# Moving the ReLU output sums from VectorE reductions into ScalarE accumulator outputs, with in-place PSUM results and reworked tail synchronisation

A Trainium2 kernel in raw Bass, reviewed for correctness before it was run.

## The reference

~~~python
import numpy as np
import jax
import jax.numpy as jnp
def _softmax(x, axis=-1):
    return jax.nn.softmax(x, axis=axis)
def _gelu(x):
    return jax.nn.gelu(x, approximate=True)
def _silu(x):
    return jax.nn.silu(x)
def _sigmoid(x):
    return jax.nn.sigmoid(x)
def _layernorm(x, axis=-1, eps=1e-05):
    m = jnp.mean(x, axis=axis, keepdims=True)
    v = jnp.var(x, axis=axis, keepdims=True)
    return (x - m) / jnp.sqrt(v + eps)
def _scatter_add(tgt, idx, src, axis=0):
    return tgt.at[idx].add(src)
def _segment_sum(src, seg, n):
    return jax.ops.segment_sum(src, seg, n)
kernel_name = 'mk_rec_standalone_d1_rec_r8_745814'
def setup_inputs(seed: int=0):
    np.random.seed(seed)
    _w = jnp.asarray
    def _rec_inputs():
        import jax
        import jax.numpy as jnp
        _rk = jax.random.key(seed)
        r_x0 = -0.000292821 + 1.00034 * jax.random.normal(jax.random.fold_in(_rk, 1), (512, 32, 64), jnp.float32)
        return r_x0
    r_x0 = _rec_inputs()
    def _L0_rec_setup():
        import jax, jax.numpy as jnp
        import numpy as np
        B, M, D = (256, 32, 64)
        SIZES = (128, 128, 128)
        def _cin(x0, Ws, bs):
            h = x0
            outs = []
            n = len(Ws)
            for i in range(n):
                H = h.shape[1]
                Wk = Ws[i].reshape(Ws[i].shape[0], H, M)
                xk = jax.nn.relu(jnp.einsum('bhd,bmd,ohm->bod', h, x0, Wk) + bs[i][None, :, None])
                if i != n - 1:
                    half = xk.shape[1] // 2
                    outs.append(xk[:, :half])
                    h = xk[:, half:]
                else:
                    outs.append(xk)
            return jnp.concatenate([o.sum(axis=-1) for o in outs], axis=1)
        key = jax.random.key(seed)
        ks = jax.random.split(key, 7)
        x0 = jax.random.normal(ks[0], (B, M, D), dtype=jnp.float32)
        inp = {'x0': x0}
        prev = M
        for i, s in enumerate(SIZES):
            inp[f'W{i + 1}'] = jax.random.normal(ks[1 + 2 * i], (s, prev * M), dtype=jnp.float32) * 0.05
            inp[f'b{i + 1}'] = jnp.zeros((s,), dtype=jnp.float32)
            prev = s // 2 if i != len(SIZES) - 1 else s
        return inp
    _L0_rec_all = _L0_rec_setup()
    _L0_rec_in = {k: v for k, v in _L0_rec_all.items() if k in ('W1', 'b1', 'W2', 'b2', 'W3', 'b3')}
    del _L0_rec_all
    return {'r_x0': r_x0, 'L0_rec_W1': _L0_rec_in['W1'], 'L0_rec_b1': _L0_rec_in['b1'], 'L0_rec_W2': _L0_rec_in['W2'], 'L0_rec_b2': _L0_rec_in['b2'], 'L0_rec_W3': _L0_rec_in['W3'], 'L0_rec_b3': _L0_rec_in['b3']}
def reference(r_x0, L0_rec_W1, L0_rec_b1, L0_rec_W2, L0_rec_b2, L0_rec_W3, L0_rec_b3):
    import jax
    import jax.numpy as jnp
    def _L0_rec_ref(x0, W1, b1, W2, b2, W3, b3):
        import jax, jax.numpy as jnp
        import numpy as np
        B, M, D = (256, 32, 64)
        SIZES = (128, 128, 128)
        def _cin(x0, Ws, bs):
            h = x0
            outs = []
            n = len(Ws)
            for i in range(n):
                H = h.shape[1]
                Wk = Ws[i].reshape(Ws[i].shape[0], H, M)
                xk = jax.nn.relu(jnp.einsum('bhd,bmd,ohm->bod', h, x0, Wk) + bs[i][None, :, None])
                if i != n - 1:
                    half = xk.shape[1] // 2
                    outs.append(xk[:, :half])
                    h = xk[:, half:]
                else:
                    outs.append(xk)
            return jnp.concatenate([o.sum(axis=-1) for o in outs], axis=1)
        return _cin(x0, (W1, W2, W3), (b1, b2, b3))
    y = _L0_rec_ref(r_x0, L0_rec_W1, L0_rec_b1, L0_rec_W2, L0_rec_b2, L0_rec_W3, L0_rec_b3)
    return y
_drawn_inputs = setup_inputs
def setup_inputs(seed=0):
    import zlib
    import numpy as np
    out = dict(_drawn_inputs(seed))
    spreads = {'L0_rec_b1': (0.0, 0.34), 'L0_rec_b2': (0.0, 0.398), 'L0_rec_b3': (0.0, 0.358)}
    factors = {}
    for name, (base, spread) in spreads.items():
        noise = np.random.default_rng([zlib.crc32(name.encode()), seed]).standard_normal(out[name].shape)
        drawn = base * np.exp(spread * noise) if base else spread * noise
        out[name] = jnp.asarray(drawn.astype(out[name].dtype))
    for name, factor in factors.items():
        out[name] = (out[name] * factor).astype(out[name].dtype)
    return out
~~~

## The kernel before

This version passed the check below.

~~~python
import concourse.bass as bass
from concourse import mybir
from contextlib import ExitStack
import numpy as np
B, M, D = 512, 32, 64
HID, OUT = 64, 128
TOK = B * D
T = 512
BT = T // D
TILES = TOK // T
BLK = 32
NB = 128 // BLK
XC = M // NB
ROWS = 128 + XC
G = 4
Q = 4
MIXED = 2
PARTS = {1: 2, 2: 1}
HEADS = 2
WARM = 4
XSLOTS, PSLOTS, HSLOTS, LSLOTS = 4, 4, 4, 3
BANKS = 2
BLOCKS = B // 128
def x_rows():
    n = np.arange(ROWS)
    return (n % BLK + XC * (n // BLK)) % M
def shift_rows():
    p = np.arange(128)[:, None]
    return p % BLK, x_rows()[p + np.arange(XC)[None, :]]
def live(t):
    return 0 <= t < TILES
def kind(i, layer, q):
    if layer == 0:
        return "plain" if i < HEADS else "pool"
    return ("vector", "pool", "mixed" if PARTS[layer] else "plain", "pool")[q]
def parts(i, layer, q):
    k = kind(i, layer, q)
    return slice(G, G) if k == "plain" else slice(G - PARTS[layer], G) if k == "mixed" else slice(0, G)
def chunk_order(layer):
    whole = [G * MIXED + c for c in range(G - PARTS[layer])]
    return [c for c in range(G * Q) if c not in whole] + whole
ORDER = {layer: chunk_order(layer) for layer in (1, 2)}
NP = {layer: G * (Q - 1) + PARTS[layer] for layer in (1, 2)}
def spread_by_act(t):
    return t == 0
GROUPS = [(i, layer, q) for i in range(TILES + 2) for layer in range(3) if live(i - layer)
          for q in range(Q if layer else 1)]
def numbered(*kinds):
    return {g: n for n, g in enumerate(g for g in GROUPS if kind(*g) in kinds)}
POOL_NO, VECTOR_NO, PLAIN_NO = numbered("pool", "mixed"), numbered("vector"), numbered("plain", "mixed")
SPLIT_NO, SLOT_NO = numbered("pool", "vector", "mixed"), numbered("pool", "plain", "mixed")
SPLITS, SLOTTED = list(SPLIT_NO), list(SLOT_NO)
LAYER_NO = {u: n for n, u in enumerate((i, layer) for i in range(TILES + 2) for layer in range(3) if live(i - layer))}
LAYERS = list(LAYER_NO)
USE_NO = {u: n for n, u in enumerate((i, layer, lay) for i in range(TILES + 2) for layer in range(3) if live(i - layer)
                                     for lay in range(2 if layer else 1))}
USES = list(USE_NO)
def cin_kernel(nc, xrows, xdup, w1, w1t, w2, w3, bias, ident_in, out):
    f32, f32r = mybir.dt.float32, mybir.dt.float32r
    ALU, ACT, AX = mybir.AluOpType, mybir.ActivationFunctionType, mybir.AxisListType
    ctx = ExitStack()
    with ctx:
        def sb(name, shape, dt=f32):
            return ctx.enter_context(nc.sbuf_tensor(name, shape, dt))
        def ps(name, shape):
            return ctx.enter_context(nc.psum_tensor(name, shape, f32))
        def sem(name):
            return ctx.enter_context(nc.semaphore(name))
        W5 = sb("W5", [128, OUT])
        W1H, W1L = sb("W1H", [128, G, OUT], f32r), sb("W1L", [128, G, OUT], f32r)
        WF = {n: sb(f"WF{n}", [128, G * Q - NP[n], OUT]) for n in (1, 2)}
        WH = {n: sb(f"WH{n}", [128, NP[n], OUT], f32r) for n in (1, 2)}
        WL = {n: sb(f"WL{n}", [128, NP[n], OUT], f32r) for n in (1, 2)}
        bias_sb = sb("bias_sb", [128, 3])
        ident = sb("ident", [128, 128])
        X = sb("X", [128, XSLOTS, XC, T])
        XD = sb("XD", [128, T])
        H = [sb("H2", [128, 2, T]), sb("H3", [128, 2, T])]
        ZN = sb("ZN", [128, T])
        ZS = sb("ZS", [128, PSLOTS, G, T])
        ZH = sb("ZH", [128, HSLOTS, G, T], f32r)
        ZL = sb("ZL", [128, LSLOTS, G, T], f32r)
        R12 = sb("R12", [128, T])
        R3 = sb("R3", [128, T])
        S12 = sb("S12", [128, B + BT])
        S3 = sb("S3", [128, B])
        W1 = X[:, 2, 0, :].rearrange("p (g o) -> p g o", g=G)
        W1T = X[:, 2, 1, :].rearrange("p (g o) -> p g o", g=G)
        staged = X[:, 3, :, :].rearrange("p j (g o) -> p (j g) o", g=G)
        WS = {1: staged[:, 0:NP[1], :], 2: staged[:, NP[1]:NP[1] + NP[2], :]}
        OUTS = X[:, 0, 0:2, :].rearrange("p a (b c) -> p (a b) c", b=2)
        ACC = [ps(f"ACC{n}", [128, T]) for n in range(BANKS)]
        HP = [ps(f"HP{n}", [128, T]) for n in range(BANKS)]
        ZP = ps("ZP", [128, G, T])
        TR = [ZP[:, n, :] for n in range(BLOCKS)]
        w1_loaded, w5_loaded = sem("w1_loaded"), sem("w5_loaded")
        ws_loaded = [sem("ws_loaded2"), sem("ws_loaded3")]
        wf_loaded = [sem("wf_loaded2"), sem("wf_loaded3")]
        bias_loaded, ident_loaded = sem("bias_loaded"), sem("ident_loaded")
        w1_summed, w1_high, w1_low = sem("w1_summed"), sem("w1_high"), sem("w1_low")
        w_high, w_low = sem("w_high"), sem("w_low")
        cleared, blank = sem("cleared"), sem("blank")
        x_head = [sem(f"x_head{n}") for n in range(HEADS)]
        x_loaded = [sem(f"x_loaded{n}") for n in range(XSLOTS)]
        xd_loaded = sem("xd_loaded")
        lay0_loaded = [sem("lay0_loaded2"), sem("lay0_loaded3")]
        lay1_loaded = [sem("lay1_loaded2"), sem("lay1_loaded3")]
        operand_copied = sem("operand_copied")
        narrow_ready, narrow_used = sem("narrow_ready"), sem("narrow_used")
        product_ready, vector_ready = sem("product_ready"), sem("vector_ready")
        plain_used = sem("plain_used")
        high_ready, high_used = sem("high_ready"), sem("high_used")
        low_by_pool, low_by_dve, low_used = sem("low_by_pool"), sem("low_by_dve"), sem("low_used")
        hidden_done = [sem("hidden_done2"), sem("hidden_done3")]
        relu_done = [sem(f"relu_done{n}") for n in range(3)]
        sums12, sums3 = sem("sums12"), sem("sums3")
        tr_done, tr12_done = sem("tr_done"), sem("tr12_done")
        outs_ready, out12_ready, stored = sem("outs_ready"), sem("out12_ready"), sem("stored")
        block = ctx.enter_context(nc.Block())
        def wait_low(engine, g):
            if kind(*g) == "vector":
                engine.wait_ge(low_by_dve, VECTOR_NO[g] + 1)
            else:
                engine.wait_ge(low_by_pool, POOL_NO[g] + 1)
        def wait_relu(engine, i, layer):
            engine.wait_ge(relu_done[layer], i - layer + 1)
        def spread_hidden(engine, t, layer):
            engine.wait_ge(hidden_done[layer], t + 1)
            lay0, lay1 = H[layer][:, 0, :], H[layer][:, 1, :]
            src = HID if layer == 0 else 0
            rows = lay0[src:src + HID, :]
            engine.dma_start(lay0[HID - src:2 * HID - src, :], rows).then_inc(lay0_loaded[layer], 16)
            engine.dma_start(lay1[BLK:BLK + HID, :], rows).then_inc(lay1_loaded[layer], 16)
            engine.dma_start(lay1[0:BLK, :], rows[BLK:HID, :]).then_inc(lay1_loaded[layer], 16)
            engine.dma_start(lay1[128 - BLK:128, :], rows[0:BLK, :]).then_inc(lay1_loaded[layer], 16)
        @block.sync
        def _(sp):
            def load_x(t):
                src = bass.AP(xrows.tensor, t * ROWS * T, [[T, 128], [1, XC * T]])
                to = X[:, t % XSLOTS, :, :].rearrange("p j t -> p (j t)")
                sp.dma_start(to, src).then_inc(x_loaded[t % XSLOTS], 16)
            def load_x_half(t, half):
                src = bass.AP(xrows.tensor, (t * ROWS + G * half) * T, [[T, 128], [1, G * T]])
                to = X[:, t, G * half:G * half + G, :].rearrange("p j t -> p (j t)")
                sp.dma_start(to, src).then_inc(x_loaded[t] if half else x_head[t], 16)
            def load_xd(t):
                if t >= 1:
                    sp.wait_ge(operand_copied, USE_NO[t - 1, 0, 0] + 1)
                sp.dma_start(XD[:, :], xdup[t, :, :]).then_inc(xd_loaded, 16)
            def load_weights(w, wd):
                n = NP[w + 1]
                sp.dma_start(WS[w + 1], wd[:, 0:n, :]).then_inc(ws_loaded[w], 16)
                sp.dma_start(WF[w + 1][:, :, :], wd[:, n:G * Q, :]).then_inc(wf_loaded[w], 16)
            load_xd(0)
            load_x_half(0, 0)
            sp.dma_start(W1, w1[:, 0:G, :]).then_inc(w1_loaded, 16)
            sp.dma_start(W1T, w1t).then_inc(w1_loaded, 16)
            sp.dma_start(W5[:, :], w1[:, G, :]).then_inc(w5_loaded, 16)
            load_x_half(0, 1)
            sp.dma_start(bias_sb[:, :], bias).then_inc(bias_loaded, 16)
            load_xd(1)
            load_x_half(1, 0)
            load_weights(0, w2)
            load_x_half(1, 1)
            load_weights(1, w3)
            sp.dma_start(ident[:, :], ident_in).then_inc(ident_loaded, 16)
            for i in range(TILES + 2):
                t = i + 1
                if live(t) and t >= HEADS:
                    load_xd(t)
                    if t == 2:
                        sp.wait_ge(w1_low, 1)
                        sp.wait_ge(plain_used, HEADS)
                    if t == 3:
                        sp.wait_ge(w_low, 2)
                    if t >= XSLOTS:
                        sp.wait_ge(product_ready, SLOT_NO[t - XSLOTS + 2, 2, Q - 1] + 1)
                    load_x(t)
                if live(i) and not spread_by_act(i):
                    spread_hidden(sp, i, 0)
                if live(i - 1) and not spread_by_act(i - 1):
                    spread_hidden(sp, i - 1, 1)
            for n in range(BLOCKS - 1):
                sp.wait_ge(outs_ready, n + 1)
                sp.dma_start(out[128 * n:128 * n + 128, :], OUTS[:, n, :]).then_inc(stored, 16)
            last = BLOCKS - 1
            sp.wait_ge(out12_ready, 1)
            sp.dma_start(out[128 * last:B, 0:OUT], OUTS[:, last, 0:OUT]).then_inc(stored, 16)
            sp.wait_ge(outs_ready, BLOCKS)
            sp.dma_start(out[128 * last:B, OUT:2 * OUT], OUTS[:, last, OUT:2 * OUT]).then_inc(stored, 16)
            sp.wait_ge(stored, 16 * (BLOCKS + 1))
        @block.vector
        def _(dve):
            nc.vector.memset(S12[HID:2 * HID, 0:BT], 0.0).then_inc(cleared, 1)
            nc.vector.memset(S12[0:HID, B:B + BT], 0.0).then_inc(cleared, 1)
            def sum_w1():
                dve.wait_ge(w1_loaded, 32)
                w = W1[:, 1:G, :]
                nc.vector.tensor_tensor(w, w, W1T[:, 1:G, :], ALU.add).then_inc(w1_summed, 1)
            def low_w1():
                dve.wait_ge(w1_high, 1)
                nc.vector.tensor_tensor(W1L[:, :, :], W1, W1H[:, :, :], ALU.subtract).then_inc(w1_low, 1)
            def low_weights(w):
                dve.wait_ge(w_high, w + 1)
                nc.vector.tensor_tensor(WL[w + 1][:, :, :], WS[w + 1], WH[w + 1][:, :, :], ALU.subtract).then_inc(w_low, 1)
            def product(i, layer, q):
                g = i, layer, q
                t, u = i - layer, USE_NO[i, layer, q // 2]
                dve.wait_ge(operand_copied, u + 1)
                if layer == 0:
                    if i < HEADS:
                        dve.wait_ge(x_head[i], 16)
                    else:
                        dve.wait_ge(x_loaded[i % XSLOTS], 16 * (i // XSLOTS + 1))
                p, c = HP[u % BANKS][:, :].ap
                h = bass.AP(HP[u % BANKS][:, :].tensor, HP[u % BANKS][:, :].offset, [list(p), [0, G], list(c)])
                x = X[:, t % XSLOTS, G * (q % 2):G * (q % 2) + G, :]
                if kind(*g) == "vector":
                    if VECTOR_NO[g] >= 1:
                        dve.wait_ge(low_by_dve, VECTOR_NO[g])
                    nc.vector.tensor_tensor(ZP[:, :, :], h, x, ALU.mult).then_inc(vector_ready, 1)
                    return
                m = SLOT_NO[g]
                if m >= PSLOTS:
                    before = SLOTTED[m - PSLOTS]
                    if kind(*before) != "pool":
                        dve.wait_ge(plain_used, PLAIN_NO[before] + 1)
                    if kind(*before) != "plain":
                        dve.wait_ge(low_by_pool, POOL_NO[before] + 1)
                nc.vector.tensor_tensor(ZS[:, m % PSLOTS, :, :], h, x, ALU.mult).then_inc(product_ready, 1)
            def narrow(i):
                u = USE_NO[i, 0, 0]
                if i < HEADS:
                    dve.wait_ge(x_loaded[i], 16)
                if i >= 1:
                    dve.wait_ge(narrow_used, i)
                nc.vector.tensor_tensor(ZN[:, :], HP[u % BANKS][:, :], X[:, i % XSLOTS, G, :],
                                        ALU.mult).then_inc(narrow_ready, 1)
            def low(i, layer, q):
                n = SPLIT_NO[i, layer, q]
                if n >= LSLOTS:
                    dve.wait_ge(low_used, n - LSLOTS + 1)
                dve.wait_ge(high_ready, n + 1)
                nc.vector.tensor_tensor(ZL[:, n % LSLOTS, :, :], ZP[:, :, :], ZH[:, n % HSLOTS, :, :],
                                        ALU.subtract).then_inc(low_by_dve, 1)
            def sum12(i):
                lo, hi = (0 if live(i) else HID), (2 * HID if live(i - 1) else HID)
                if live(i):
                    dve.wait_ge(relu_done[0], i + 1)
                if live(i - 1):
                    dve.wait_ge(relu_done[1], i)
                nc.vector.reduce_sum(S12[lo:hi, BT * i:BT * i + BT],
                                     R12[lo:hi, :].rearrange("p (b d) -> p b d", d=D), AX.X).then_inc(sums12, 1)
            def sum3(t):
                dve.wait_ge(relu_done[2], t + 1)
                nc.vector.reduce_sum(S3[:, BT * t:BT * t + BT],
                                     R3[:, :].rearrange("p (b d) -> p b d", d=D), AX.X).then_inc(sums3, 1)
            def gather12(n):
                if n < BLOCKS - 1:
                    dve.wait_ge(tr_done, n + 1)
                else:
                    dve.wait_ge(tr12_done, BLOCKS)
                tr, o = TR[n], OUTS[:, n, :]
                nc.vector.tensor_copy(o[:, 0:HID], tr[:, 0:HID])
                last = nc.vector.tensor_copy(o[:, HID:2 * HID], tr[:, OUT + HID:2 * OUT])
                if n == BLOCKS - 1:
                    last.then_inc(out12_ready, 1)
            def gather3(n):
                dve.wait_ge(tr_done, n + 1)
                nc.vector.tensor_copy(OUTS[:, n, OUT:2 * OUT], TR[n][:, 2 * OUT:3 * OUT]).then_inc(outs_ready, 1)
            for i in range(TILES + 3):
                if live(i):
                    product(i, 0, 0)
                    if i == 0:
                        sum_w1()
                    narrow(i)
                if i == 1:
                    low_w1()
                if i == 2:
                    low_weights(1)
                if live(i - 1):
                    product(i, 1, 0)
                    if i == 1:
                        low_weights(0)
                    product(i, 1, 1)
                    if i == 1:
                        low(i, 1, 0)
                    product(i, 1, 2)
                if 0 <= i - 1 <= TILES:
                    sum12(i - 1)
                if live(i - 1):
                    if i > 1:
                        low(i, 1, 0)
                    product(i, 1, 3)
                if live(i - 2):
                    product(i, 2, 0)
                    product(i, 2, 1)
                    product(i, 2, 2)
                    if live(i - 3):
                        sum3(i - 3)
                    low(i, 2, 0)
                    product(i, 2, 3)
            for n in range(BLOCKS - 1):
                gather12(n)
                gather3(n)
            gather12(BLOCKS - 1)
            sum3(TILES - 1)
            gather3(BLOCKS - 1)
        @block.gpsimd
        def _(pool):
            nc.gpsimd.memset(R3[:, :], 0.0).then_inc(blank, 1)
            for g in POOL_NO:
                n, m = SPLIT_NO[g], SLOT_NO[g]
                if n >= LSLOTS:
                    pool.wait_ge(low_used, n - LSLOTS + 1)
                pool.wait_ge(high_ready, n + 1)
                c = parts(*g)
                nc.gpsimd.tensor_tensor(ZL[:, n % LSLOTS, c, :], ZS[:, m % PSLOTS, c, :], ZH[:, n % HSLOTS, c, :],
                                        ALU.subtract).then_inc(low_by_pool, 1)
        @block.scalar
        def _(act):
            def wait_use(u):
                i, layer, lay = USES[u]
                if layer == 0:
                    act.wait_ge(narrow_ready, i + 1)
                else:
                    act.wait_ge(product_ready, SLOT_NO[i, layer, 2 * lay + 1] + 1)
            def copy_operand(i, layer, lay):
                u, t = USE_NO[i, layer, lay], i - layer
                if layer == 0:
                    act.wait_ge(xd_loaded, 16 * (t + 1))
                    src = XD[:, :]
                else:
                    if lay == 0:
                        act.wait_ge(lay0_loaded[layer - 1], 16 * (t + 1))
                    else:
                        act.wait_ge(lay1_loaded[layer - 1], 48 * (t + 1))
                    src = H[layer - 1][:, lay, :]
                if u >= BANKS:
                    wait_use(u - BANKS)
                nc.scalar.activation(HP[u % BANKS][:, :], src, ACT.Copy).then_inc(operand_copied, 1)
            def high(i, layer, q):
                g = i, layer, q
                if kind(*g) == "plain":
                    return
                n = SPLIT_NO[g]
                if n >= HSLOTS:
                    act.wait_ge(high_used, n - HSLOTS + 1)
                    wait_low(act, SPLITS[n - HSLOTS])
                c = parts(*g)
                if kind(*g) == "vector":
                    act.wait_ge(vector_ready, VECTOR_NO[g] + 1)
                    src = ZP[:, c, :]
                else:
                    act.wait_ge(product_ready, SLOT_NO[g] + 1)
                    src = ZS[:, SLOT_NO[g] % PSLOTS, c, :]
                nc.scalar.activation(ZH[:, n % HSLOTS, c, :], src, ACT.Copy).then_inc(high_ready, 1)
            def relu(t, layer):
                acc = ACC[LAYER_NO[t + layer, layer] % BANKS]
                if layer == 0 and t < HEADS:
                    act.wait_ge(narrow_used, t + 1)
                else:
                    act.wait_ge(low_used, SPLIT_NO[t + layer, layer, Q - 1 if layer else 0] + 1)
                b = bias_sb[:, layer:layer + 1]
                if layer == 2:
                    if t >= 1:
                        act.wait_ge(sums3, t)
                    nc.scalar.activation(R3[:, :], acc[:, :], ACT.Relu, bias=b).then_inc(relu_done[2], 1)
                    return
                hid, rest = (slice(HID, 2 * HID), slice(0, HID))[::1 if layer == 0 else -1]
                if t >= 1:
                    act.wait_ge(operand_copied, USE_NO[t + layer, layer + 1, 1] + 1)
                nc.scalar.activation(H[layer][hid, 0, :], acc[hid, :], ACT.Relu,
                                     bias=b[hid, :]).then_inc(hidden_done[layer], 1)
                if spread_by_act(t):
                    spread_hidden(act, t, layer)
                if t + layer >= 1:
                    act.wait_ge(sums12, t + layer)
                nc.scalar.activation(R12[rest, :], acc[rest, :], ACT.Relu,
                                     bias=b[rest, :]).then_inc(relu_done[layer], 1)
            def high_w1():
                act.wait_ge(w1_summed, 1)
                nc.scalar.activation(W1H[:, :, :], W1, ACT.Copy).then_inc(w1_high, 1)
            def high_weights(w):
                act.wait_ge(ws_loaded[w], 16)
                nc.scalar.activation(WH[w + 1][:, :, :], WS[w + 1], ACT.Copy).then_inc(w_high, 1)
            copy_operand(0, 0, 0)
            for i in range(TILES + 2):
                if live(i - 1):
                    copy_operand(i, 1, 1)
                if live(i):
                    high(i, 0, 0)
                if live(i - 2):
                    relu(i - 2, 1)
                if live(i - 1):
                    high(i, 1, 0)
                if live(i - 2):
                    copy_operand(i, 2, 0)
                if live(i - 1):
                    high(i, 1, 1)
                if i == TILES + 1:
                    copy_operand(i, 2, 1)
                    high(i, 2, 0)
                if live(i - 3):
                    relu(i - 3, 2)
                if live(i - 1):
                    high(i, 1, 2)
                if live(i - 2) and i <= TILES:
                    copy_operand(i, 2, 1)
                if live(i - 1):
                    high(i, 1, 3)
                if i == 0:
                    high_w1()
                    act.wait_ge(bias_loaded, 16)
                    copy_operand(1, 0, 0)
                if live(i):
                    relu(i, 0)
                if live(i - 2) and i <= TILES:
                    high(i, 2, 0)
                if live(i + 1) and i >= 1:
                    copy_operand(i + 1, 0, 0)
                if live(i - 2):
                    high(i, 2, 1)
                if live(i):
                    copy_operand(i + 1, 1, 0)
                if i < 2:
                    high_weights(i)
                if live(i - 2):
                    high(i, 2, 2)
                    high(i, 2, 3)
            relu(TILES - 1, 2)
        @block.tensor
        def _(pe):
            def wait_bank(i, layer):
                n = LAYER_NO[i, layer]
                if n >= BANKS:
                    wait_relu(pe, *LAYERS[n - BANKS])
                return ACC[n % BANKS][:, :]
            def plain(g, acc, w, chunks, first):
                pe.wait_ge(product_ready, SLOT_NO[g] + 1)
                m = SLOT_NO[g]
                for n, c in enumerate(chunks):
                    last = nc.tensor.matmul(acc, w[:, n, :], ZS[:, m % PSLOTS, c, :], start=(first and n == 0), stop=False)
                last.then_inc(plain_used, 1)
            def split_high(g, acc, wh, wl, first):
                n, chunks = SPLIT_NO[g], range(G)[parts(*g)]
                pe.wait_ge(high_ready, n + 1)
                for k, c in enumerate(chunks):
                    nc.tensor.matmul(acc, wl[:, k, :], ZH[:, n % HSLOTS, c, :], start=(first and k == 0), stop=False)
                for k, c in enumerate(chunks):
                    last = nc.tensor.matmul(acc, wh[:, k, :], ZH[:, n % HSLOTS, c, :], start=False, stop=False)
                last.then_inc(high_used, 1)
            def split_low(g, acc, wh, end):
                n, chunks = SPLIT_NO[g], range(G)[parts(*g)]
                wait_low(pe, g)
                for k, c in enumerate(chunks):
                    last = nc.tensor.matmul(acc, wh[:, k, :], ZL[:, n % LSLOTS, c, :],
                                            start=False, stop=(end and k == len(chunks) - 1))
                last.then_inc(low_used, 1)
            def narrow(i, acc, end):
                pe.wait_ge(narrow_ready, i + 1)
                nc.tensor.matmul(acc, W5[:, :], ZN[:, :], start=False, stop=end).then_inc(narrow_used, 1)
            def layer1(i):
                g, acc = (i, 0, 0), wait_bank(i, 0)
                if i == 0:
                    pe.wait_ge(w1_summed, 1)
                    pe.wait_ge(w5_loaded, 16)
                if i == HEADS:
                    pe.wait_ge(w1_low, 1)
                if kind(*g) == "plain":
                    plain(g, acc, W1, range(G), True)
                    narrow(i, acc, True)
                else:
                    split_high(g, acc, W1H, W1L, True)
                    narrow(i, acc, False)
                    split_low(g, acc, W1H, True)
            def group(i, layer, q, acc):
                g = i, layer, q
                if kind(*g) in ("plain", "mixed"):
                    plain(g, acc, WF[layer], range(parts(*g).start), False)
                if kind(*g) != "plain":
                    k = ORDER[layer].index(G * q + parts(*g).start)
                    wh, wl = WH[layer][:, k:k + G, :], WL[layer][:, k:k + G, :]
                    split_high(g, acc, wh, wl, q == 0)
                    split_low(g, acc, wh, q == Q - 1)
            def turn12(n):
                a = 128 * n
                nc.tensor.transpose(TR[n][:, 0:OUT], S12[:, a:a + 128], ident[:, :])
                nc.tensor.transpose(TR[n][:, OUT:2 * OUT], S12[:, a + BT:a + BT + 128],
                                    ident[:, :]).then_inc(tr12_done, 1)
            def turn3(n):
                a = 128 * n
                nc.tensor.transpose(TR[n][:, 2 * OUT:3 * OUT], S3[:, a:a + 128], ident[:, :]).then_inc(tr_done, 1)
            def keep_warm(acc, count):
                for _ in range(count):
                    nc.tensor.matmul(acc, R3[:, 0:OUT], R3[:, :], start=True, stop=True)
            pe.wait_ge(blank, 1)
            keep_warm(ACC[0][:, :], WARM)
            for i in range(TILES + 2):
                if live(i):
                    layer1(i)
                for layer in (1, 2):
                    if not live(i - layer):
                        continue
                    acc = wait_bank(i, layer)
                    if i == 1:
                        keep_warm(acc, WARM)
                    if i == layer:
                        pe.wait_ge(wf_loaded[layer - 1], 16)
                        pe.wait_ge(w_low, layer)
                    for q in range(Q):
                        if i == TILES + 1 and q == Q - 1:
                            pe.wait_ge(cleared, 2)
                            pe.wait_ge(ident_loaded, 16)
                            pe.wait_ge(sums12, TILES + 1)
                            pe.wait_ge(sums3, 128 * (BLOCKS - 1) // BT)
                            for n in range(BLOCKS - 1):
                                turn12(n)
                                turn3(n)
                            turn12(BLOCKS - 1)
                        group(i, layer, q, acc)
            pe.wait_ge(sums3, TILES)
            turn3(BLOCKS - 1)
def kernel(**inputs):
    import concourse.bacc as bacc
    from concourse.bass_utils import run_bass_kernel_spmd
    f = {k: np.asarray(v) for k, v in inputs.items()}
    hrow, xrow = shift_rows()
    x = f["r_x0"].reshape(TILES, BT, M, D).transpose(0, 2, 1, 3).reshape(TILES, M, T)
    xdup = np.concatenate([x] * NB, axis=1)
    w = f["L0_rec_W1"].reshape(OUT, M, M)
    w1 = w[:, hrow, xrow[:, :G + 1]].transpose(1, 2, 0)
    w1t = w[:, xrow[:, :G], hrow].transpose(1, 2, 0)
    upper_first = np.r_[HID:OUT, 0:HID]
    def arranged(w, order, chunks):
        w = w.reshape(OUT, HID, M)[order]
        half = (np.arange(128) // BLK)[:, None] % 2
        lays = [w[:, BLK * ((half + lay) % 2) + hrow, xrow] for lay in (0, 1)]
        return np.concatenate(lays, axis=2).transpose(1, 2, 0)[:, chunks]
    arrays = {
        "xrows": x[:, x_rows()], "xdup": xdup, "w1": w1, "w1t": w1t,
        "w2": arranged(f["L0_rec_W2"], upper_first, ORDER[1]),
        "w3": arranged(f["L0_rec_W3"], np.arange(OUT), ORDER[2]),
        "bias": np.stack([f["L0_rec_b1"], f["L0_rec_b2"][upper_first], f["L0_rec_b3"]], axis=1),
        "ident": np.eye(128, dtype=x.dtype),
    }
    arrays = {"in_" + k: np.ascontiguousarray(v) for k, v in arrays.items()}
    nc = bacc.Bacc("TRN2", target_bir_lowering=False, num_devices=1)
    args = [nc.dram_tensor(k, v.shape, mybir.dt.from_np(v.dtype), kind="ExternalInput").ap() for k, v in arrays.items()]
    args.append(nc.dram_tensor("out", (B, 2 * OUT), mybir.dt.float32, kind="ExternalOutput").ap())
    cin_kernel(nc, *args)
    return run_bass_kernel_spmd(nc, [arrays], core_ids=[0]).results[0]["out"]
~~~

## The change

The change takes the per-batch sum over the embedding dimension off VectorE. Each ReLU over summed rows becomes eight ScalarE activations of 64 columns. Each of these writes its result back into its own PSUM columns and puts the row sum straight into one column of `S12` or `S3` through `accum_out`. The staging tiles `R12` and `R3` and the semaphores `sums12` and `sums3` go away, a zeroed `BLANK` tile feeds the warm-up matmuls, and TensorE takes its tail ordering from `relu_done` and `out12_ready`.

~~~diff
--- before.py
+++ after.py
@@ -79,10 +79,9 @@
         ZN = sb("ZN", [128, T])
         ZS = sb("ZS", [128, PSLOTS, G, T])
         ZH = sb("ZH", [128, HSLOTS, G, T], f32r)
         ZL = sb("ZL", [128, LSLOTS, G, T], f32r)
-        R12 = sb("R12", [128, T])
-        R3 = sb("R3", [128, T])
+        BLANK = sb("BLANK", [128, T])
         S12 = sb("S12", [128, B + BT])
         S3 = sb("S3", [128, B])
         W1 = X[:, 2, 0, :].rearrange("p (g o) -> p g o", g=G)
         W1T = X[:, 2, 1, :].rearrange("p (g o) -> p g o", g=G)
@@ -112,9 +111,8 @@
         high_ready, high_used = sem("high_ready"), sem("high_used")
         low_by_pool, low_by_dve, low_used = sem("low_by_pool"), sem("low_by_dve"), sem("low_used")
         hidden_done = [sem("hidden_done2"), sem("hidden_done3")]
         relu_done = [sem(f"relu_done{n}") for n in range(3)]
-        sums12, sums3 = sem("sums12"), sem("sums3")
         tr_done, tr12_done = sem("tr_done"), sem("tr12_done")
         outs_ready, out12_ready, stored = sem("outs_ready"), sem("out12_ready"), sem("stored")
         block = ctx.enter_context(nc.Block())
         def wait_low(engine, g):
@@ -242,20 +240,8 @@
                     dve.wait_ge(low_used, n - LSLOTS + 1)
                 dve.wait_ge(high_ready, n + 1)
                 nc.vector.tensor_tensor(ZL[:, n % LSLOTS, :, :], ZP[:, :, :], ZH[:, n % HSLOTS, :, :],
                                         ALU.subtract).then_inc(low_by_dve, 1)
-            def sum12(i):
-                lo, hi = (0 if live(i) else HID), (2 * HID if live(i - 1) else HID)
-                if live(i):
-                    dve.wait_ge(relu_done[0], i + 1)
-                if live(i - 1):
-                    dve.wait_ge(relu_done[1], i)
-                nc.vector.reduce_sum(S12[lo:hi, BT * i:BT * i + BT],
-                                     R12[lo:hi, :].rearrange("p (b d) -> p b d", d=D), AX.X).then_inc(sums12, 1)
-            def sum3(t):
-                dve.wait_ge(relu_done[2], t + 1)
-                nc.vector.reduce_sum(S3[:, BT * t:BT * t + BT],
-                                     R3[:, :].rearrange("p (b d) -> p b d", d=D), AX.X).then_inc(sums3, 1)
             def gather12(n):
                 if n < BLOCKS - 1:
                     dve.wait_ge(tr_done, n + 1)
                 else:
@@ -285,31 +271,26 @@
                     product(i, 1, 1)
                     if i == 1:
                         low(i, 1, 0)
                     product(i, 1, 2)
-                if 0 <= i - 1 <= TILES:
-                    sum12(i - 1)
                 if live(i - 1):
                     if i > 1:
                         low(i, 1, 0)
                     product(i, 1, 3)
                 if live(i - 2):
                     product(i, 2, 0)
                     product(i, 2, 1)
                     product(i, 2, 2)
-                    if live(i - 3):
-                        sum3(i - 3)
                     low(i, 2, 0)
                     product(i, 2, 3)
             for n in range(BLOCKS - 1):
                 gather12(n)
                 gather3(n)
             gather12(BLOCKS - 1)
-            sum3(TILES - 1)
             gather3(BLOCKS - 1)
         @block.gpsimd
         def _(pool):
-            nc.gpsimd.memset(R3[:, :], 0.0).then_inc(blank, 1)
+            nc.gpsimd.memset(BLANK[:, :], 0.0).then_inc(blank, 1)
             for g in POOL_NO:
                 n, m = SPLIT_NO[g], SLOT_NO[g]
                 if n >= LSLOTS:
                     pool.wait_ge(low_used, n - LSLOTS + 1)
@@ -354,31 +335,32 @@
                 else:
                     act.wait_ge(product_ready, SLOT_NO[g] + 1)
                     src = ZS[:, SLOT_NO[g] % PSLOTS, c, :]
                 nc.scalar.activation(ZH[:, n % HSLOTS, c, :], src, ACT.Copy).then_inc(high_ready, 1)
+            def relu_sums(acc, rows, b, to, t, done):
+                for n in range(BT):
+                    d = slice(D * n, D * n + D)
+                    last = nc.scalar.activation(acc[rows, d], acc[rows, d], ACT.Relu, bias=b[rows, :],
+                                                accum_out=to[rows, BT * t + n:BT * t + n + 1])
+                last.then_inc(done, 1)
             def relu(t, layer):
                 acc = ACC[LAYER_NO[t + layer, layer] % BANKS]
                 if layer == 0 and t < HEADS:
                     act.wait_ge(narrow_used, t + 1)
                 else:
                     act.wait_ge(low_used, SPLIT_NO[t + layer, layer, Q - 1 if layer else 0] + 1)
                 b = bias_sb[:, layer:layer + 1]
                 if layer == 2:
-                    if t >= 1:
-                        act.wait_ge(sums3, t)
-                    nc.scalar.activation(R3[:, :], acc[:, :], ACT.Relu, bias=b).then_inc(relu_done[2], 1)
+                    relu_sums(acc, slice(0, 2 * HID), b, S3, t, relu_done[2])
                     return
                 hid, rest = (slice(HID, 2 * HID), slice(0, HID))[::1 if layer == 0 else -1]
                 if t >= 1:
                     act.wait_ge(operand_copied, USE_NO[t + layer, layer + 1, 1] + 1)
                 nc.scalar.activation(H[layer][hid, 0, :], acc[hid, :], ACT.Relu,
                                      bias=b[hid, :]).then_inc(hidden_done[layer], 1)
                 if spread_by_act(t):
                     spread_hidden(act, t, layer)
-                if t + layer >= 1:
-                    act.wait_ge(sums12, t + layer)
-                nc.scalar.activation(R12[rest, :], acc[rest, :], ACT.Relu,
-                                     bias=b[rest, :]).then_inc(relu_done[layer], 1)
+                relu_sums(acc, rest, b, S12, t + layer, relu_done[layer])
             def high_w1():
                 act.wait_ge(w1_summed, 1)
                 nc.scalar.activation(W1H[:, :, :], W1, ACT.Copy).then_inc(w1_high, 1)
             def high_weights(w):
@@ -492,9 +474,9 @@
                 a = 128 * n
                 nc.tensor.transpose(TR[n][:, 2 * OUT:3 * OUT], S3[:, a:a + 128], ident[:, :]).then_inc(tr_done, 1)
             def keep_warm(acc, count):
                 for _ in range(count):
-                    nc.tensor.matmul(acc, R3[:, 0:OUT], R3[:, :], start=True, stop=True)
+                    nc.tensor.matmul(acc, BLANK[:, 0:OUT], BLANK[:, :], start=True, stop=True)
             pe.wait_ge(blank, 1)
             keep_warm(ACC[0][:, :], WARM)
             for i in range(TILES + 2):
                 if live(i):
@@ -511,16 +493,18 @@
                     for q in range(Q):
                         if i == TILES + 1 and q == Q - 1:
                             pe.wait_ge(cleared, 2)
                             pe.wait_ge(ident_loaded, 16)
-                            pe.wait_ge(sums12, TILES + 1)
-                            pe.wait_ge(sums3, 128 * (BLOCKS - 1) // BT)
+                            pe.wait_ge(relu_done[0], TILES)
+                            pe.wait_ge(relu_done[1], TILES)
+                            pe.wait_ge(relu_done[2], 128 * (BLOCKS - 1) // BT)
                             for n in range(BLOCKS - 1):
                                 turn12(n)
                                 turn3(n)
                             turn12(BLOCKS - 1)
                         group(i, layer, q, acc)
-            pe.wait_ge(sums3, TILES)
+            pe.wait_ge(relu_done[2], TILES)
+            pe.wait_ge(out12_ready, 1)
             turn3(BLOCKS - 1)
 def kernel(**inputs):
     import concourse.bacc as bacc
     from concourse.bass_utils import run_bass_kernel_spmd
~~~

## The check

The check is the build for the chip, then a run in the instruction-level simulator with its race detector on. The run must end, and the outputs must be finite and agree with the reference within bounds. The ways it can end:

A. it passes
B. a data race: two accesses to the same memory (SBUF, PSUM or DRAM) that nothing orders, a PSUM bank conflict among them
C. a semaphore race: a wait that different increments can meet, or an increment or clear that is not ordered with a wait and can change what the wait sees
D. deadlock or hang: instructions wait on each other for ever, whether the build finds the cycle, the simulator stops, or the run times out
E. NaN or inf turns up in an output or on the way
F. wrong values: finite, but they differ from the reference by more than the check allows
G. a read of memory that was never written or still holds another tile's data, or an access out of bounds
H. the build refuses the kernel: no space, an operand or instruction that the hardware rules do not allow, or a check of the builder such as low-precision accumulation
I. the chip stops the program with an error

## The review, before the run

**ACC banks (most changed use).** ScalarE now writes as well as reads `acc`. The writes follow `act.wait_ge(low_used, ...)` or `narrow_used`, and both mark the last matmul of the group. TensorE reuses a bank only after `wait_relu(pe, *LAYERS[n - BANKS])`. `relu_done` is raised by the eighth activation, so the `hid` read and the seven earlier pieces precede it in ScalarE's FIFO. The old kernel relied on the same in-order completion: the `hid` read was covered only by the later `relu_done`, and `gather12` signals only its second copy.

The next group's first matmul has `start=True` over the full [128, 512], so the rectified values left in PSUM are overwritten. As the Trainium skill's PSUM page states, ScalarE writes do not change the written-bits. VectorE never touches ACC.

**In-place slices.** The slices `D * n` to `D * n + D` are disjoint, and each instruction's input equals its output. The `hid` rows and `rest` rows are opposite 64-partition halves, so the hidden activation reads raw sums. Operands start at partition 0 or 64 consistently in `acc`, `b` and `to`.

**S12 and S3 coverage.**
- Layer 0 writes rows 0–63, columns 8t to 8t+7, so 0–511.
- Layer 1 passes `t + layer` and writes rows 64–127, columns 8–519.
- The two memsets cover rows 64–127, columns 0–7, and rows 0–63, columns 512–519. These are disjoint from ScalarE's writes and are ordered to TensorE by `cleared`.
- S3 gets columns 0–511 on all 128 rows.
- `turn12(3)` reads columns 384–511 and 392–519, all written.

**Tail waits.** `relu_done[0]` and `relu_done[1]` reach 64 each, one per tile. `relu(63, 1)` runs at the start of ScalarE's trip 65 and needs only TensorE's trip 64, so TensorE waiting at q=3 of trip 65 closes no cycle. `relu_done[2] >= 48` covers columns 0–383, exactly what `turn3(0..2)` reads. The final `relu_done[2] >= 64` follows `group(65, 2, 3)`, whose `low_used` releases `relu(63, 2)`.

**TR[3] bank.** VectorE's `gather12(3)` reads the bank that `turn3(3)` writes. The old order came through `sum3(TILES - 1)` standing after that gather on VectorE. With it removed, `pe.wait_ge(out12_ready, 1)` restores the order. VectorE needs only `tr_done` 3 and `tr12_done` 4 first, both issued earlier by TensorE, so there is no deadlock.

**Orderings the removed VectorE waits might have supplied.**
- HP reuse: `wait_use` on `narrow_ready` or `product_ready`.
- ZS reuse: `plain_used` and `low_by_pool`; GpSimd itself waited on `high_ready`, which covers ScalarE's read.
- ZP reuse: VectorE's `low` waits `high_ready` before the next vector product. TensorE's transposes into ZP follow `wait_low` for group (65, 2, 0).
- ZH: `high_used` plus `wait_low`. ZL: `low_used`. ZN: `narrow_used`.
- X slots: `product_ready` of layer 2, q=3. OUTS over slot 0 is preceded only by VectorE's own reads and a waited load.
- H: `operand_copied` before the new hidden rows; spread DMAs are waited through `lay0_loaded` and `lay1_loaded`.

None depends on `sums12` or `sums3`.

**Semaphores.** `relu_done` has one incrementing engine. `out12_ready` has one increment and two waiters. No removed name is still referenced.

**BLANK.** GpSimd writes it once, TensorE waits `blank`, and nobody rewrites it. SBUF use falls by one 2 KiB row per partition.

**Numerics.** The sum is 64 fp32 values of the ReLU output, the same quantity `reduce_sum` took. Relu and Copy need no new activation set.

**Least trusted place.** The `accum_out` semantics deserve the least trust. The code needs each instruction to start its accumulator afresh, to overwrite the column, and to be complete when the returned instruction's `then_inc` fires. If the column were added to, the instruction would read unwritten S12. If the accumulator carried over between instructions, values would be wrong. If the semaphore preceded the accumulator write, the transposes would race. One [P, 1] fp32 output per activation is the ordinary use of this operand, and nothing in the code departs from it.

Chances: A 88%, B 4%, C 1%, D 1%, E 1%, F 2%, G 1%, H 2%, I 0%.

Forecast: A

## The result

The version passed the check. It also gave the right result on a Trainium2 chip.

## An earlier try

An earlier version of this change failed with a data race:

~~~text
RaceCondition: Single-core race (core 0)
WRITE(R) without proper synchronization with prior op READ(R) which is PE instruction #18, but this WRITE is only synchronized with PE instructions through #14.
Prior Instruction I-10029 :  PE Matmult out=[dt.float32@ACC0_set:[[512, 128], [1, 512]]] in=[dt.float32@R_set:[[512, 128], [1, 512]], dt.float32@R_set:[[512, 128], [1, 128]]] start_tensor_calc=True stop_tensor_calc=True tile_size=(128, 128) tile_position=(0, 0) 
Current Instruction I-4798 : ACT Activation out=[dt.float32@R_set:[[512, 64], [1, 64]], dt.float32@S12_set+8:[[520, 64], [1, 1]]] in=[dt.float32@ACC1_set:[[512, 64], [1, 64]], dt.float32@bias_sb_set:[[3, 64], [1, 1]], 1, 0] func=ActivationFunctionType.Relu 
~~~

From that version to this one:

~~~diff
--- before.py
+++ after.py
@@ -80,7 +80,7 @@
         ZS = sb("ZS", [128, PSLOTS, G, T])
         ZH = sb("ZH", [128, HSLOTS, G, T], f32r)
         ZL = sb("ZL", [128, LSLOTS, G, T], f32r)
-        R = sb("R", [128, T])
+        BLANK = sb("BLANK", [128, T])
         S12 = sb("S12", [128, B + BT])
         S3 = sb("S3", [128, B])
         W1 = X[:, 2, 0, :].rearrange("p (g o) -> p g o", g=G)
@@ -289,7 +289,7 @@
             gather3(BLOCKS - 1)
         @block.gpsimd
         def _(pool):
-            nc.gpsimd.memset(R[:, :], 0.0).then_inc(blank, 1)
+            nc.gpsimd.memset(BLANK[:, :], 0.0).then_inc(blank, 1)
             for g in POOL_NO:
                 n, m = SPLIT_NO[g], SLOT_NO[g]
                 if n >= LSLOTS:
@@ -339,7 +339,7 @@
             def relu_sums(acc, rows, b, to, t, done):
                 for n in range(BT):
                     d = slice(D * n, D * n + D)
-                    last = nc.scalar.activation(R[rows, d], acc[rows, d], ACT.Relu, bias=b[rows, :],
+                    last = nc.scalar.activation(acc[rows, d], acc[rows, d], ACT.Relu, bias=b[rows, :],
                                                 accum_out=to[rows, BT * t + n:BT * t + n + 1])
                 last.then_inc(done, 1)
             def relu(t, layer):
@@ -475,7 +475,7 @@
                 nc.tensor.transpose(TR[n][:, 2 * OUT:3 * OUT], S3[:, a:a + 128], ident[:, :]).then_inc(tr_done, 1)
             def keep_warm(acc, count):
                 for _ in range(count):
-                    nc.tensor.matmul(acc, R[:, 0:OUT], R[:, :], start=True, stop=True)
+                    nc.tensor.matmul(acc, BLANK[:, 0:OUT], BLANK[:, :], start=True, stop=True)
             pe.wait_ge(blank, 1)
             keep_warm(ACC[0][:, :], WARM)
             for i in range(TILES + 2):
~~~

## Why

**BLANK, where the earlier try failed.** That try had one tile `R`. GpSimd zeroed it, the warm-up matmuls read it, and `relu_sums` wrote its discarded output there.

The numbers in the report can be counted out. TensorE issues 4 warm-up matmuls (#1–4). `layer1(0)` adds 4 plain ones and 1 narrow (#5–9), and `layer1(1)` adds 5 more (#10–14). The burst under `if i == 1:` is then #15–18.

The writer has output `S12_set+8` on 64 partitions and input `ACC1`. That is the first piece of `relu(1, 0)`: `BT * 1 + 0` is 8, and (1, 0) has layer number 1. It waits `act.wait_ge(narrow_used, t + 1)`, which is 2, and so covers TensorE through #14. The burst comes later in TensorE's order, so nothing ordered the write of `R` after those reads.

The kernel before the change avoided this by keeping two tiles. TensorE never read `R12`. After its memset, `R3` was first written by `relu(0, 2)`, whose `low_used` wait covers a group of TensorE's trip 2, after the burst. Here `BLANK` is written only by the memset, and `pe.wait_ge(blank, 1)` orders every read of it.

**ACC banks, the new place for the discarded output.** `nc.scalar.activation(acc[rows, d], acc[rows, d], ACT.Relu` writes PSUM in place.
- Before it, `relu` waits for the increment on the group's last matmul.
- After it, `wait_bank` makes the bank's next user wait for `relu_done`, which rises on the eighth piece.
- For example, the second burst writes ACC0 as layer number 2. It waits for (0, 0), while `relu(1, 0)` works in ACC1.
- The next group starts with `start=True`, so the rectified leftovers are overwritten.
- The hidden activation reads the other 64 partitions, so the in-place write cannot alter its input.

An increment on the first of the eight pieces would have let TensorE overwrite columns that had not been summed yet (not run).

**Sum columns.** Layer 0 writes columns 0–511 of the lower half of `S12`. Layer 1, shifted by `t + layer`, writes columns 8–519 of the upper half. The two memsets fill the remainder, ordered by `cleared`. A missing shift would have left columns 512–519 of the upper half unwritten, and `turn12(3)` reads them (not run).

The passing result shows that the accumulator starts fresh for each activation and overwrites its column. A carry-over would give wrong sums, and an add into the column would read memory that was never written (ending G).

**Tail.** `relu_done[2] >= 48` covers the S3 columns 0–383 that the first three `turn3` calls read.

`sums3` used to carry a second order: `sum3(TILES - 1)` stood after `gather12(BLOCKS - 1)` on VectorE. `relu_done` comes from ScalarE and says nothing about that gather. `pe.wait_ge(out12_ready, 1)` puts the order back. Without it, `turn3(3)` could write the bank of `TR[3]` while VectorE reads it, in disjoint columns but the same bank (not run).

**Not settled.** No run leaves out `out12_ready`. No run separates the two halves of the fix: the private `BLANK`, and the in-place output instead of a separate discard tile. The count above suggests that a separate tile which TensorE never reads would also have removed the reported race. Nothing printed shows whether the change is faster.

## On a chip

The chip run gave the right result, so little is open on the values. A simulator pass alone leaves open whether the chip's real timing keeps the orders the simulator assumed, such as the last accumulator column having landed when the eighth piece raises `relu_done`. This rests on the code and the reported chip result; no timing is shown.

## The review in hindsight

The forecast was right. Two steps decided it. One traced each ACC bank from the group's last matmul through the `relu_done` raised by the eighth activation to `wait_bank`. The other was the line "GpSimd writes it once, TensorE waits `blank`, and nobody rewrites it." The second closes exactly the hazard that broke the earlier try, whose zero tile was rewritten by ScalarE with nothing ordering the write after a second warm-up burst.

The review also saw that removing `sum3(TILES - 1)` removed an order on the `TR[3]` bank, and that the `out12_ready` wait restores it.

The `BLANK` step was right and enough for this version. It came late and was short, without noting that `keep_warm` runs again at trip 1, after the matmul that releases `relu(1, 0)`. The place it trusted least, `accum_out`, held.

## What to carry to other kernels

When scratch tiles are merged or an output is sent to an existing tile, list every reader of that tile, including warm-up or dummy instructions issued later in the program. Check that the writer's wait covers the last read that must come before the write, and that reads meant to come after it wait for the writer; a semaphore raised by an instruction the reading engine issued before that last read does not cover it.

When a semaphore is replaced by one from another engine, ask what else stood before the old increment in its engine's order. Add a wait for each such order that is still needed.
